# A change to a kernel

A Trainium2 kernel in raw Bass for eight cores. Each change is traced through the code before it is run; then its result is given, and at the end why.

## The inputs

From the reference program:

~~~python
kernel_name = 'mk_dlrm_tower_d1_rec_r8_92f896'
~~~

The reference program's inputs, by name, type and shape, before any split over the cores:

~~~text
dense_ctx: float32 [512, 16]
ids: int32 [512, 39]
tbl_0: float32 [125000, 16]
tbl_1: float32 [1000, 16]
tbl_2: float32 [1000, 16]
tbl_3: float32 [125000, 16]
tbl_4: float32 [125000, 16]
tbl_5: float32 [1000, 16]
tbl_6: float32 [1250, 16]
tbl_7: float32 [125000, 16]
tbl_8: float32 [12500, 16]
tbl_9: float32 [125000, 16]
tbl_10: float32 [125000, 16]
tbl_11: float32 [125000, 16]
tbl_12: float32 [125000, 16]
tbl_13: float32 [1000, 16]
tbl_14: float32 [125000, 16]
tbl_15: float32 [1250, 16]
tbl_16: float32 [1250, 16]
tbl_17: float32 [1250, 16]
tbl_18: float32 [1000, 16]
tbl_19: float32 [125000, 16]
tbl_20: float32 [12500, 16]
tbl_21: float32 [1250, 16]
tbl_22: float32 [1250, 16]
tbl_23: float32 [125000, 16]
tbl_24: float32 [12500, 16]
tbl_25: float32 [12500, 16]
tbl_26: float32 [1250, 16]
tbl_27: float32 [1250, 16]
tbl_28: float32 [1250, 16]
tbl_29: float32 [12500, 16]
tbl_30: float32 [1250, 16]
tbl_31: float32 [1000, 16]
tbl_32: float32 [1000, 16]
tbl_33: float32 [1250, 16]
tbl_34: float32 [125000, 16]
tbl_35: float32 [125000, 16]
tbl_36: float32 [1000, 16]
tbl_37: float32 [12500, 16]
tbl_38: float32 [1250, 16]
W_top1: float32 [272, 512]
b_top1: float32 [512]
W_top2: float32 [512, 256]
b_top2: float32 [256]
W_top3: float32 [256, 1]
L0_rec_W1: float32 [128, 39, 39]
L0_rec_b1: float32 [128]
L0_rec_W2: float32 [128, 128, 39]
L0_rec_b2: float32 [128]
~~~

## The kernel

This version passes the check below. Parts that the changes do not touch are left out, as marked.

~~~python
from contextlib import ExitStack
import concourse.bass as bass
from concourse import mybir
F32 = mybir.dt.float32
F32R = mybir.dt.float32r
I32 = mybir.dt.int32
ALU = mybir.AluOpType
ACT = mybir.ActivationFunctionType
AX = mybir.AxisListType
CORES = 8
P = 128
M = 39
D = 16
S = 128
BLOCK = 32
BLOCKS = P // BLOCK
BLOCK_ROWS = BLOCK // D
TILE_ROWS = P // D
REST_FIELDS = 8
TILES_IN_UNIT = 2
UNIT_ROWS = TILES_IN_UNIT * TILE_ROWS
UNIT_COLS = TILES_IN_UNIT * P
REST_COLS = TILES_IN_UNIT * REST_FIELDS
SHIFTS = (M + 1) // 2
PAIRS = SHIFTS * M
FULL_CHUNKS = PAIRS // P
REST = PAIRS - FULL_CHUNKS * P
PAIR_CHUNKS = FULL_CHUNKS + 1
QUADRANT = 32
RING_FIELDS = M + SHIFTS - 1
PIECES = [slice(0, 4), slice(4, PAIR_CHUNKS)]
FIRST_SHIFTS = slice(0, -(-PIECES[0].stop * P // M))
PRODUCTS = 3
PRODUCTS_BY = [1, 3]
REST_CHUNK = FULL_CHUNKS
HI_HI, LO_HI, HI_LO = [slice(i * QUADRANT, (i + 1) * QUADRANT) for i in range(3)]
FIELDS_IN_BANK = 4
BANKS = -(-M // FIELDS_IN_BANK)
SHORT = BANKS * FIELDS_IN_BANK - M
BANK = FIELDS_IN_BANK * S
OWNERS = ["SVSVSSVSVV", "SSVVSSSVVS", "SSVVSSSVVS", "SSVVSSSVVS",
          "SSVVSSSVVS", "SSVVSSSVVS", "SVSVSVSVSV", "SVSVSVSVSV"]
LAST_IN_FOLD = 1
RING = {"V": 3, "S": 3}
X2_RING = 4
# ... lines 46 to 48 left out
POOL_FIRST = [("rows", 0), ("rows", 1), ("rows", 2), ("w1", 0), ("w2", 0),
# ... lines 50 to 52 left out
V_SUMS = 2
TOTAL = slice(V_SUMS, V_SUMS + FIELDS_IN_BANK)
LAST_BANKS = slice(TOTAL.stop, TOTAL.stop + LAST_IN_FOLD * FIELDS_IN_BANK)
BEFORE = -1
PREPARED_AT = {
# ... lines 58 to 64 left out
LAYER1_AT = {1: [12, 13, 13, 14, 14], 2: [31, 32, 32, 33, 34], 3: [51, 52, 53, 54, 56]}
X1_AT, X1_LO_AT, X1_COPY_AT = {1: 14, 2: 34, 3: 55}, {1: 15, 2: 35, 3: 55}, {1: 18, 2: 36, 3: 59}
P1_AT = [4, 26, 45, 64]
FOLD_AT = [14, 26, 36, 46, 58, 66, 76]
SUM_AT = [24, 45, 47, 67, 67, 78]
WARM_UP, WARM_ON, WARM_ON2 = 45, 5, 1
WARM_LAST, WARM_P2 = 14, 3
def fields_of(bank, short=0):
    width = FIELDS_IN_BANK - (SHORT if bank == short else 0)
    first = FIELDS_IN_BANK * bank - (SHORT if bank > short else 0)
    return first, width
def after(engine, semaphore, value):
    if value > 0:
        engine.wait_ge(semaphore, value)
def build(nc, idx, table, ctx_t, w1_a, w1_b, w2_t, b2, ident, sel_rows,
          w_top1, b_top1, w_top2, b_top2, w_top3, out):
    B = out.shape[0]
    TILES = B // TILE_ROWS
    UNITS = TILES // TILES_IN_UNIT
    GATHERS = TILES * BLOCK_ROWS + UNITS
    N1, N2 = w_top1.shape[1], w_top2.shape[1]
    T1, T2 = N1 // P, N2 // P
    CTX = ctx_t.shape[0]
    LAST = TILES - 1
    owner = OWNERS
    short = [owner[t].index("V") if t < LAST else owner[t].rindex("V") for t in range(TILES)]
    banks_of = {o: [owner[t].count(o) for t in range(TILES)] for o in "VS"}
    steps_of = [banks_of["S"][t] - 1 - LAST_IN_FOLD if t == LAST else 3 for t in range(TILES)]
    def banks_until(o, t):
        return sum(banks_of[o][:t])
    def accs_before(t, bank):
        return sum(fields_of(n, short[t])[1] for n in range(bank) if owner[t][n] == "V")
    def accs_until(t):
        return sum(accs_before(before, BANKS) for before in range(t))
    def pool_until(t):
        return sum(steps_of[:t])
    def nth(t, bank):
        return owner[t][:bank].count(owner[t][bank])
    with ExitStack() as ctx:
        def sb(name, shape, dt=F32):
            return ctx.enter_context(nc.sbuf_tensor(name, shape, dt))
        def psum(name, shape, dt=F32):
            return ctx.enter_context(nc.psum_tensor(name, shape, dt))
        def sem(name):
            return ctx.enter_context(nc.semaphore(name))
        idx_in = sb("idx_in", [P, 2, GATHERS], I32)
        row_idx = sb("row_idx", [P, GATHERS], I32)
        ident_f = sb("ident_f", [P, P])
# ... lines 113 to 119 left out
        w2_hi = sb("w2_hi", [S, M * S], F32R)
        w2_lo = sb("w2_lo", [S, M * S], F32R)
        b2_rows = sb("b2_rows", [P, S])
        wt1 = sb("wt1", [P, 2, N1])
        wt1_ctx = sb("wt1_ctx", [CTX + 1, N1])
        wt2 = sb("wt2", [P, T1, N2])
        wt3 = sb("wt3", [P, T2])
        bt2 = sb("bt2", [P, T2])
        ctx_sb = sb("ctx_sb", [CTX + 1, B])
        gathered = sb("gathered", [P, GATHERS, D])
        both_rests = sb("both_rests", [P, UNITS, BLOCK])
# ... lines 131 to 138 left out
        scaled = [sb(f"scaled{i}", [P, max(banks_of["S"]), BANK]) for i in range(2)]
        pool_sum = sb("pool_sum", [P, 3, BANK])
        sums = [sb(f"sums{i}", [P, LAST_BANKS.stop, S]) for i in range(2)]
        x2_sum = [sb(f"x2_sum{i}", [P, S]) for i in range(2)]
        x2 = [sb(f"x2_{i}", [P, S]) for i in range(X2_RING)]
        p1_t = sb("p1_t", [S, B])
        p2_t = sb("p2_t", [S, B])
        h1 = sb("h1", [P, T1, B])
        h2 = sb("h2", [P, T2, B])
        y_row = sb("y_row", [1, B])
        y_banks = {o: psum(f"y_banks_{o}", [P, RING[o] * BANK]) for o in "VS"}
        y_bank = {o: [y_banks[o][:, i * BANK:(i + 1) * BANK] for i in range(RING[o])] for o in "VS"}
        turn_bank = psum("turn_bank", [P, BANK])
        x1_bank = psum("x1_bank", [P, BANK])
        p2_bank = x1_bank[:, UNIT_COLS:UNIT_COLS + B]
        v_banks, s_banks = sum(banks_of["V"]), sum(banks_of["S"])
        h1_bank = [bank[:, 0:T1 // 2 * B] for bank in (turn_bank, y_bank["V"][v_banks % RING["V"]])]
        h2_bank = [y_bank["S"][0], y_bank["S"][1]]
        row_bank = y_bank["S"][2]
        idx_loaded = sem("idx_loaded")
        sel_in = sem("sel_in")
        ident_in = sem("ident_in")
# ... lines 161 to 163 left out
        top_in = sem("top_in")
        out_sent = sem("out_sent")
# ... lines 166 to 189 left out
        acc_done = sem("acc_done")
        scaled_done = sem("scaled_done")
        pool_step = sem("pool_step")
        fold_step = sem("fold_step")
        p2_full = sem("p2_full")
        p2_done = sem("p2_done")
        h1_full = sem("h1_full")
        h1_act_done = sem("h1_act_done")
        h1_dve_done = sem("h1_dve_done")
        h2_full = sem("h2_full")
        h2_act_done = sem("h2_act_done")
        h2_dve_done = sem("h2_dve_done")
        row_full = sem("row_full")
        y_done = sem("y_done")
        TOP_DMAS = 7
        def w2_cols(c):
            first, _ = fields_of(c * W2_CHUNK_BANKS)
            last, width = fields_of((c + 1) * W2_CHUNK_BANKS - 1)
            return slice(first * S, (last + width) * S)
# ... lines 209 to 212 left out
        def split_w2_low(engine, c):
            return engine.tensor_tensor(w2_lo[:, w2_cols(c)], w2_f[:, w2_cols(c)], w2_hi[:, w2_cols(c)].bitcast(F32),
                                        ALU.subtract)
        def accs_by(n):
            t = next(t for t in range(TILES) if n < banks_until("V", t + 1))
            bank = [bank for bank in range(BANKS) if owner[t][bank] == "V"][n - banks_until("V", t)]
            return accs_until(t) + accs_before(t, bank + 1)
        def pieces_for(step, slot):
            return [(t, piece) for t, steps in PREPARED_AT.items()
                    for piece, at in enumerate(steps[step]) if at == slot]
        def units_for(table, slot):
            return [u for u, at in table.items() if at == slot]
# ... lines 225 to 228 left out
        def piece_of(t, piece):
            return t * len(PIECES) + piece + 1
        def tile_cols(t):
            k = t % TILES_IN_UNIT
            return slice(k * P, (k + 1) * P)
        block = ctx.enter_context(nc.Block())
        @block.sync
        def _(sp):
            sp.dma_start(idx_in[:], idx).then_inc(idx_loaded, 16)
            sp.dma_start(ident_f[:], ident).then_inc(ident_in, 16)
            sp.dma_start(w1_sum[:], w1_a).then_inc(w1_in, 16)
            sp.dma_start(w1_other[:], w1_b).then_inc(w1_in, 16)
            sp.dma_start(sel[:], sel_rows).then_inc(sel_in, 16)
            sp.dma_start(b2_rows[:], b2.rearrange("(a s) -> a s", a=1).broadcast_to([P, S])).then_inc(bias_in, 16)
            for c in range(W2_CHUNKS):
                for piece in range(W2_PIECES):
                    cols = w2_piece(c, piece)
                    sp.dma_start(w2_f[:, cols], w2_t[:, cols]).then_inc(w2_in[c], 16)
            sp.wait_ge(rows_in[LAST], 16 * BLOCK_ROWS)
            sp.dma_start(wt1[:], w_top1[0:2 * P, :].rearrange("(t p) n -> p t n", p=P)).then_inc(top_in, 16)
            sp.dma_start(wt1_ctx[0:CTX, :], w_top1[2 * P:2 * P + CTX, :]).then_inc(top_in, 16)
            sp.dma_start(wt2[:], w_top2.rearrange("(t p) n -> p t n", p=P)).then_inc(top_in, 16)
            sp.dma_start(wt3[:], w_top3).then_inc(top_in, 16)
            sp.dma_start(wt1_ctx[CTX:CTX + 1, :], b_top1.rearrange("(a n) -> a n", a=1)).then_inc(top_in, 16)
            sp.dma_start(bt2[:], b_top2).then_inc(top_in, 16)
            sp.wait_ge(ctx_ones_set, 1)
            sp.dma_start(ctx_sb[0:CTX, :], ctx_t).then_inc(top_in, 16)
            sp.wait_ge(y_done, 1)
            sp.dma_start(out.rearrange("b a -> a b"), y_row[:]).then_inc(out_sent, 16)
            sp.wait_ge(out_sent, 16)
        @block.gpsimd
        def _(pool):
            pool.wait_ge(idx_loaded, 16)
            nc.gpsimd.tensor_tensor(row_idx[:], idx_in[:, 0, :], idx_in[:, 1, :], ALU.add).then_inc(row_idx_done, 1)
            pool.wait_ge(row_idx_done, 1)
            def gather(n, arrived):
                nc.gpsimd.indirect_dma_start(
                    out=gathered[:, n, :], out_offset=None, in_=table,
                    in_offset=bass.IndirectOffsetOnAxis(ap=row_idx[:, n:n + 1], axis=0)).then_inc(arrived, 16)
            def gather_tile(t):
                if t % TILES_IN_UNIT == 0:
                    u = t // TILES_IN_UNIT
                    gather(TILES * BLOCK_ROWS + u, rest_in[u])
                for i in range(BLOCK_ROWS):
                    gather(t * BLOCK_ROWS + i, rows_in[t])
            for step, n in POOL_FIRST:
                if step == "rows":
                    gather_tile(n)
                elif step == "w1":
                    pool.wait_ge(w1_done, 1)
                    pool.wait_ge(w1_hi_done, 1)
                    nc.gpsimd.tensor_tensor(w1_lo[:], w1_sum[:, 0:FULL_CHUNKS, :],
                                            w1_hi[:, 0:FULL_CHUNKS, :].bitcast(F32), ALU.subtract).then_inc(w1_lo_done, 1)
                else:
                    pool.wait_ge(w2_hi_done, n + 1)
                    split_w2_low(nc.gpsimd, n).then_inc(w2_lo_done[n], 1)
            def add(to, one, other):
                nc.gpsimd.tensor_tensor(to, one, other, ALU.add).then_inc(pool_step, 1)
            for t in range(TILES):
                bank = scaled[t % 2]
                total = sums[t % 2][:, TOTAL, :].rearrange("p a s -> p (a s)")
                ready, step = banks_until("S", t), pool_until(t)
                if t == LAST:
                    added = banks_of["S"][t] - LAST_IN_FOLD
                    for n in range(1, added):
                        pool.wait_ge(scaled_done, ready + n + 1)
                        pool.wait_ge(pool_step, step + n - 1)
                        if n < added - 1:
                            add(pool_sum[:, 0], bank[:, 0] if n == 1 else pool_sum[:, 0], bank[:, n])
                        else:
                            pool.wait_ge(fold_step, (t - 2) * 2 + 1)
                            add(total, pool_sum[:, 0], bank[:, n])
                    continue
                pool.wait_ge(scaled_done, ready + 4)
                after(pool, pool_step, step)
                add(pool_sum[:, 0:2], bank[:, 0:2], bank[:, 2:4])
                pool.wait_ge(scaled_done, ready + banks_of["S"][t])
                pool.wait_ge(pool_step, step + 1)
                if banks_of["S"][t] == 6:
                    add(pool_sum[:, 0:2], pool_sum[:, 0:2], bank[:, 4:6])
                else:
                    add(pool_sum[:, 0], pool_sum[:, 0], bank[:, 4])
                pool.wait_ge(pool_step, step + 2)
                after(pool, fold_step, (t - 2) * 2 + 1)
                add(total, pool_sum[:, 0], pool_sum[:, 1])
                gathered_first = sum(step == "rows" for step, _ in POOL_FIRST)
                if t + gathered_first < TILES:
                    gather_tile(t + gathered_first)
        @block.tensor
        def _(pe):
            def turn(t, piece):
                pe.wait_ge(product_done, PRODUCTS * t + PRODUCTS_BY[piece])
                if t >= TILES_IN_UNIT:
                    pe.wait_ge(pair_lo_done, piece_of(t, piece) - 1)
                chunks = PIECES[piece]
                bank = pairs_bank(t, piece)
                for i, c in enumerate(range(chunks.start, chunks.stop)):
                    last = nc.tensor.transpose(bank[:, i * P:(i + 1) * P], prod[t % 2][:, c * P:(c + 1) * P],
                                               ident_f[:])
                last.then_inc(turned, 1)
# ... lines 329 to 333 left out
            def layer1(u, part, parts):
                pieces = (u + 1) * TILES_IN_UNIT * len(PIECES)
                if part == 0:
                    after(pe, x1_done, u)
                    after(pe, x1_lo_done, u)
                    pe.wait_ge(pair_hi_done, pieces - 1)
                per_part = -(-len(passes) // parts)
                for i in range(part * per_part, min((part + 1) * per_part, len(passes))):
                    if i == PIECES[1].start:
                        pe.wait_ge(pair_hi_done, pieces)
                    if u == 0 and i == FULL_CHUNKS:
                        pe.wait_ge(w1_lo_done, 2)
                    if i == len(hi_passes):
                        pe.wait_ge(pair_lo_done, pieces)
                    weights, pairs = passes[i]
                    last = nc.tensor.matmul(x1_bank[:, 0:UNIT_COLS], weights, pairs,
                                            start=(i == 0), stop=(i == len(passes) - 1))
                if part == parts - 1:
                    last.then_inc(x1_full, 1)
            def sum_over_d(t):
                pe.wait_ge(fold_step, 2 * (t + 1))
                at = SUM_AT[t] if t < len(SUM_AT) else TILES * BANKS
                read = 1 + sum(parts[0] < at for parts in LAYER1_AT.values())
                assert not any(parts[0] < at <= parts[-1] for parts in LAYER1_AT.values())
                pe.wait_ge(x1_done, read)
                pe.wait_ge(x1_lo_done, read)
                nc.tensor.matmul(p2_bank[:, t * TILE_ROWS:(t + 1) * TILE_ROWS], x2[t % X2_RING][:], sel[:, 0:TILE_ROWS],
                                 start=True, stop=True).then_inc(p2_full, 1)
            def tile(t):
                u = t // TILES_IN_UNIT
                pe.wait_ge(x1_hi_done, u + 1)
                hi, lo = x1_hi[u % 2][:, tile_cols(t)], x1_lo[u % 2][:, tile_cols(t)]
                for bank in range(BANKS):
                    slot = t * BANKS + bank
                    for other, piece in pieces_for("turn", slot):
                        turn(other, piece)
                    for unit, parts in LAYER1_AT.items():
                        for part, at in enumerate(parts):
                            if at == slot:
                                layer1(unit, part, len(parts))
                    for other, at in enumerate(SUM_AT):
                        if at == slot:
                            sum_over_d(other)
                    if t == 0 and bank % W2_CHUNK_BANKS == 0:
                        pe.wait_ge(w2_hi_done, bank // W2_CHUNK_BANKS + 1)
                        pe.wait_ge(w2_lo_done[bank // W2_CHUNK_BANKS], 1)
                    first, width = fields_of(bank, short[t])
                    cols = slice(first * S, (first + width) * S)
                    o = owner[t][bank]
                    n = banks_until(o, t) + nth(t, bank)
                    y = y_bank[o][n % RING[o]][:, 0:width * S]
                    if n >= RING[o]:
                        if o == "V":
                            pe.wait_ge(acc_done, accs_by(n - RING[o]))
                        else:
                            pe.wait_ge(scaled_done, n - RING[o] + 1)
                    nc.tensor.matmul(y, hi, w2_hi[:, cols], start=True, stop=False)
                    nc.tensor.matmul(y, hi, w2_lo[:, cols], start=False, stop=False)
                    if bank == 0:
                        pe.wait_ge(x1_lo_done, u + 1)
                    nc.tensor.matmul(y, lo, w2_hi[:, cols], start=False, stop=True).then_inc(y_full[o], 1)
            def h1_block(i):
                return h1_bank[i // (T1 // 2)][:, i % (T1 // 2) * B:(i % (T1 // 2) + 1) * B]
            def keep_warm(bank, count):
                for _ in range(count):
                    nc.tensor.transpose(bank[:, 0:P], ident_f[:], ident_f[:])
            pe.wait_ge(ident_in, 16)
            keep_warm(x1_bank, WARM_UP)
            turn(0, 0)
            turn(0, 1)
            keep_warm(x1_bank, WARM_ON)
            turn(1, 0)
            turn(1, 1)
            keep_warm(x1_bank, WARM_ON2)
            pe.wait_ge(w1_hi_done, 1)
            layer1(0, 0, 1)
            for t, piece in pieces_for("turn", BEFORE):
                turn(t, piece)
            pe.wait_ge(sel_in, 16)
            for t in range(TILES):
                tile(t)
            pe.wait_ge(top_in, 16 * TOP_DMAS)
            pe.wait_ge(p1_done, UNITS)
            pe.wait_ge(pair_lo_done, TILES * len(PIECES))
            pe.wait_ge(acc_done, accs_by(v_banks - RING["V"]))
            for i in range(T1):
                units = slice(i * P, (i + 1) * P)
# ... lines 421 to 423 left out
                                 skip_group_check=True)
            for t in range(len(SUM_AT), LAST):
                sum_over_d(t)
            keep_warm(x1_bank, WARM_LAST)
            sum_over_d(LAST)
            pe.wait_ge(scaled_done, s_banks)
            keep_warm(row_bank, WARM_P2)
            pe.wait_ge(p2_done, 1)
            for i in range(T1):
                last = nc.tensor.matmul(h1_block(i), wt1[:, 1, i * P:(i + 1) * P], p2_t[:], start=False,
                                        stop=((i + 1) % (T1 // 2) == 0), skip_group_check=True)
                if (i + 1) % (T1 // 2) == 0:
                    last.then_inc(h1_full, 1)
            for half, done in enumerate((h1_act_done, h1_dve_done)):
                pe.wait_ge(done, 1)
                for u in range(T2):
                    for i in range(half * T1 // 2, (half + 1) * T1 // 2):
                        last = nc.tensor.matmul(h2_bank[u][:, 0:B], wt2[:, i, u * P:(u + 1) * P], h1[:, i, :],
                                                start=(i == 0), stop=(i == T1 - 1), skip_group_check=True)
                    if half == 1:
                        last.then_inc(h2_full, 1)
            pe.wait_ge(h2_act_done, 1)
            pe.wait_ge(h2_dve_done, 1)
            for u in range(T2):
                last = nc.tensor.matmul(row_bank[0:1, 0:B], wt3[:, u:u + 1], h2[:, u, :],
                                        start=(u == 0), stop=(u == T2 - 1))
            last.then_inc(row_full, 1)
        @block.scalar
        def _(act):
            def split_w2(c):
                act.wait_ge(w2_in[c], 16 * W2_PIECES)
                nc.scalar.activation(w2_hi[:, w2_cols(c)], w2_f[:, w2_cols(c)], ACT.Copy).then_inc(w2_hi_done, 1)
            def pairs_high(t, piece):
                act.wait_ge(turned, piece_of(t, piece))
                after(act, x1_full, t // TILES_IN_UNIT)
                nc.scalar.activation(pair_hi[:, PIECES[piece], tile_cols(t)],
                                     pairs_bank(t, piece).rearrange("p (c n) -> p c n", n=P), ACT.Copy
                                     ).then_inc(pair_hi_done, 1)
            def x1_high(u):
                act.wait_ge(x1_full, u + 1)
                nc.scalar.activation(x1_hi[u % 2][:], x1_bank[:, 0:UNIT_COLS], ACT.Relu).then_inc(x1_hi_done, 1)
            def copy_x1(u):
                act.wait_ge(x1_lo_done, u + 1)
                after(act, p1_done, u - 1)
                nc.scalar.activation(x1[u % 2][:], x1_bank[:, 0:UNIT_COLS], ACT.Relu).then_inc(x1_done, 1)
            def tile(t):
                act.wait_ge(x0_done, t + 1)
                for bank in range(BANKS):
                    slot = t * BANKS + bank
                    for other, piece in pieces_for("high", slot):
                        pairs_high(other, piece)
                    for c in units_for(W2_HIGH_AT, slot):
                        split_w2(c)
                    for unit in units_for(X1_AT, slot):
                        x1_high(unit)
                    for unit in units_for(X1_COPY_AT, slot):
                        copy_x1(unit)
                    if t == 0 and bank == 2:
                        copy_x1(0)
                    if owner[t][bank] != "S":
                        continue
                    first, width = fields_of(bank, short[t])
                    own = nth(t, bank)
                    n = banks_until("S", t) + own
                    act.wait_ge(y_full["S"], n + 1)
                    if own == 0:
                        after(act, pool_step, pool_until(t - 1) - 1 if t >= 2 else 0)
                    to = scaled[t % 2][:, own]
                    if t == LAST and own >= banks_of["S"][t] - LAST_IN_FOLD:
                        at = LAST_BANKS.start + (own - banks_of["S"][t] + LAST_IN_FOLD) * FIELDS_IN_BANK
                        to = sums[t % 2][:, at:at + FIELDS_IN_BANK, :].rearrange("p a s -> p (a s)")
                    for f in range(width):
                        last = nc.scalar.activation(
                            to[:, f * S:(f + 1) * S], y_bank["S"][n % RING["S"]][:, f * S:(f + 1) * S],
                            ACT.Copy, scale=x0[:, t, first + f:first + f + 1])
                    last.then_inc(scaled_done, 1)
            act.wait_ge(w1_done, 1)
            nc.scalar.activation(w1_hi[:], w1_sum[:], ACT.Copy).then_inc(w1_hi_done, 1)
            split_w2(0)
            split_w2(1)
# ... lines 504 to 508 left out
            x1_high(0)
            for t in range(TILES):
                tile(t)
            act.wait_ge(h1_full, 1)
            nc.scalar.activation(h1[:, 0:T1 // 2, :].rearrange("p i b -> p (i b)"), h1_bank[0], ACT.Relu
                                 ).then_inc(h1_act_done, 1)
            act.wait_ge(h2_full, 1)
            nc.scalar.activation(h2[:, 0, :], h2_bank[0][:, 0:B], ACT.Relu, bias=bt2[:, 0:1]).then_inc(h2_act_done, 1)
        @block.vector
        def _(dve):
            def split_w2(c):
                dve.wait_ge(w2_hi_done, c + 1)
                split_w2_low(nc.vector, c).then_inc(w2_lo_done[c], 1)
            def place_x0(t):
                dve.wait_ge(rows_in[t], 16 * BLOCK_ROWS)
# ... lines 524 to 561 left out
                def twice(first):
                    return fields[:, first:first + REST].rearrange("p (a f) -> p a f", a=1).broadcast_to([P, 2, REST])
                nc.vector.tensor_tensor(more, twice(RING_FIELDS - REST), twice(M - REST), ALU.mult
                                        ).then_inc(product_done, 1)
            def pairs_low(t, piece):
# ... lines 567 to 571 left out
                if full.stop < PIECES[piece].stop:
                    rest = pair_hi[HI_LO, REST_CHUNK, tile_cols(t)]
                    last = nc.vector.tensor_tensor(rest, bank[HI_LO, REST_CHUNK - full.start], rest.bitcast(F32),
                                                   ALU.subtract)
                last.then_inc(pair_lo_done, 1)
            def split_x1(u):
                dve.wait_ge(x1_hi_done, u + 1)
                nc.vector.scalar_tensor_tensor(out=x1_lo[u % 2][:], in0=x1_bank[:, 0:UNIT_COLS], scalar=0.0,
                                               in1=x1_hi[u % 2][:].bitcast(F32), op0=ALU.max, op1=ALU.subtract
                                               ).then_inc(x1_lo_done, 1)
            def sum_x1(u):
                dve.wait_ge(x1_done, u + 1)
                nc.vector.tensor_reduce(p1_t[:, u * UNIT_ROWS:(u + 1) * UNIT_ROWS],
                                        x1[u % 2][:].rearrange("h (b d) -> h b d", d=D), AX.X, ALU.add
                                        ).then_inc(p1_done, 1)
            def sum_blocks(to, t, blocks):
                return nc.vector.tensor_reduce(to, sums[t % 2][:, blocks, :].rearrange("p a s -> p s a"), AX.X, ALU.add)
            def fold(t):
                dve.wait_ge(acc_done, accs_until(t + 1))
                dve.wait_ge(pool_step, pool_until(t + 1))
                blocks = slice(0, TOTAL.stop)
                if t == LAST and LAST_IN_FOLD:
                    dve.wait_ge(scaled_done, banks_until("S", t + 1))
                    blocks = slice(0, LAST_BANKS.stop)
                sum_blocks(x2_sum[t % 2][:], t, blocks).then_inc(fold_step, 1)
                dve.wait_ge(fold_step, 2 * t + 1)
                after(dve, p2_full, t - X2_RING + 1)
                nc.vector.tensor_scalar(x2[t % X2_RING][:], x2_sum[t % 2][:], 0.0, None, ALU.max).then_inc(fold_step, 1)
            def prepare(slot):
                for c in units_for(W2_LOW_AT, slot):
                    split_w2(c)
                for other, _ in pieces_for("x0", slot):
                    u = other // TILES_IN_UNIT
                    if u > 1 and other % TILES_IN_UNIT == 0:
                        turn_rest(u)
                        take_first_rest(u)
                        place_rest(u)
                    place_x0(other)
                    wrap_x0(other)
                for other, _ in pieces_for("product", slot):
                    multiply_pairs(other)
                for other, piece in pieces_for("low", slot):
                    pairs_low(other, piece)
            def tile(t):
                for bank in range(BANKS):
                    slot = t * BANKS + bank
                    if slot in P1_AT:
                        sum_x1(P1_AT.index(slot))
                    prepare(slot)
                    for unit in units_for(X1_LO_AT, slot):
                        split_x1(unit)
                    if slot in FOLD_AT:
                        fold(FOLD_AT.index(slot))
                    if owner[t][bank] != "V":
                        continue
                    first, width = fields_of(bank, short[t])
                    n = banks_until("V", t) + nth(t, bank)
                    dve.wait_ge(y_full["V"], n + 1)
                    for f in range(width):
                        own_step = accs_before(t, bank) + f
                        step = accs_until(t) + own_step
                        y = y_bank["V"][n % RING["V"]][:, f * S:(f + 1) * S]
                        x = x0[:, t, first + f:first + f + 1]
                        acc = sums[t % 2][:, own_step % V_SUMS, :]
                        after(dve, acc_done, step - 1)
                        if own_step == 0:
                            after(dve, fold_step, (t - 2) * 2 + 1)
                        if own_step == 1:
                            nc.vector.tensor_scalar(acc, y, x, None, ALU.mult).then_inc(acc_done, 1)
                        else:
                            start = own_step == 0
                            nc.vector.scalar_tensor_tensor(out=acc, in0=y, scalar=x, in1=b2_rows[:] if start else acc,
                                                           op0=ALU.mult, op1=ALU.add).then_inc(acc_done, 1)
            for i in range(2):
                nc.vector.memset(prod[i][:, PAIRS:PAIR_CHUNKS * P], 0.0).then_inc(pads_zeroed, 1)
            nc.vector.memset(ctx_sb[:], 1.0).then_inc(ctx_ones_set, 1)
            dve.wait_ge(pads_zeroed, 2)
            for i in range(2):
                for one in (PAIRS, PAIRS + QUADRANT):
                    last = nc.vector.memset(prod[i][:, one:one + 1], 1.0)
                last.then_inc(ones_set, 1)
            dve.wait_ge(w1_in, 32)
            nc.vector.tensor_tensor(w1_sum[:], w1_sum[:], w1_other[:], ALU.add).then_inc(w1_done, 1)
            turn_rest(0)
            take_first_rest(0)
# ... lines 657 to 675 left out
            dve.wait_ge(bias_in, 16)
            for t in range(TILES):
                tile(t)
            fold(LAST)
            dve.wait_ge(p2_full, TILES)
            nc.vector.tensor_copy(p2_t[:], p2_bank).then_inc(p2_done, 1)
            dve.wait_ge(h1_full, 2)
            nc.vector.tensor_scalar(h1[:, T1 // 2:T1, :].rearrange("p i b -> p (i b)"), h1_bank[1], 0.0, None, ALU.max
                                    ).then_inc(h1_dve_done, 1)
            dve.wait_ge(h2_full, T2)
            nc.vector.tensor_scalar(h2[:, 1, :], h2_bank[1][:, 0:B], bt2[:, 1:2], 0.0, ALU.add, ALU.max
                                    ).then_inc(h2_dve_done, 1)
            dve.wait_ge(row_full, 1)
            nc.vector.tensor_copy(y_row[:], row_bank[0:1, 0:B]).then_inc(y_done, 1)
def kernel(**inputs):
    import numpy as np
    import concourse.bacc as bacc
# ... lines 693 to 695 left out
    def dram(name, array, each=False):
        drams[name] = nc.dram_tensor(name, array.shape, mybir.dt.from_np(array.dtype), kind="ExternalInput").ap()
        if not each:
            shared[name] = array
# ... lines 700 to 709 left out
    two = some & (shift > 0)
    w1_a[some] = w1[here[some], there[some]]
    w1_b[two] = w1[there[two], here[two]]
    for rows in (HI_HI, LO_HI):
        w1_a[rows.start + REST, REST_CHUNK] = np.asarray(inputs["L0_rec_b1"])
    w2 = np.ascontiguousarray(np.transpose(np.asarray(inputs["L0_rec_W2"]), (1, 2, 0))).reshape(S, M * S)
    def columns(name):
        return np.ascontiguousarray(np.asarray(inputs[name]).reshape(-1, P).T)
    sel_rows = np.zeros((P, TILE_ROWS + BLOCK_ROWS), np.float32)
    for p in range(P):
        sel_rows[p, p // D] = 1
# ... lines 721 to 737 left out
    for core in range(CORES):
# ... lines 739 to 750 left out
    dram("w_top1", np.asarray(inputs["W_top1"]))
    dram("b_top1", np.asarray(inputs["b_top1"]))
    dram("w_top2", np.asarray(inputs["W_top2"]))
    dram("b_top2", columns("b_top2"))
    dram("w_top3", columns("W_top3"))
    out = nc.dram_tensor("out", (rows, 1), F32, kind="ExternalOutput").ap()
    build(nc, out=out, **drams)
    r = run_bass_kernel_spmd(nc, [{**shared, **own} for own in each], core_ids=list(range(CORES)))
    return np.concatenate([r.results[core]["out"] for core in range(CORES)])
~~~

## The check

Each version is built for the chip and then run in the instruction-level simulator with its race detector on. The run must end, and the outputs must be finite and agree with the reference within bounds. A version can fail by a data race, a semaphore race, a deadlock, NaN or inf, wrong values, a read of memory that it has not written, or a refusal by the build. The simulator fills memory that was never written with NaN and refuses most reads of bytes that still belong to an earlier tile. The race detector takes semaphore waits and drains, with what follows from them, as order. Queue order serves between TensorE's matmuls and transposes, except in the row-tile case below; on another engine it does not order a compute instruction's write after an earlier compute instruction's read, whatever the distance. It also counts as data races, when nothing orders them, two engines on one PSUM bank and 32-partition quadrant, reads included; two matmuls from different row tiles of one tiling mode into one bank and quadrant; and two Pool instructions in which different Q7 cores both read or both write the same 16 partitions, the cores being counted from each operand's start partition. A wait on an engine's compute instruction covers its earlier compute instructions. Most reads of SBUF or PSUM bytes last written under another tensor's name are refused, padding included.

## Change 1, to the kernel above

~~~diff
--- before.py
+++ after.py
@@ -39,7 +39,7 @@
 SHORT = BANKS * FIELDS_IN_BANK - M
 BANK = FIELDS_IN_BANK * S
 OWNERS = ["SVSVSSVSVV", "SSVVSSSVVS", "SSVVSSSVVS", "SSVVSSSVVS",
-          "SSVVSSSVVS", "SSVVSSSVVS", "SVSVSVSVSV", "SVSVSVSVSV"]
+          "SSVVSSSVVS", "SSVVSSSVVS", "SVSVSVSVSV", "VSVSVSVSVS"]
 LAST_IN_FOLD = 1
 RING = {"V": 3, "S": 3}
 X2_RING = 4
@@ -65,10 +65,14 @@
 LAYER1_AT = {1: [12, 13, 13, 14, 14], 2: [31, 32, 32, 33, 34], 3: [51, 52, 53, 54, 56]}
 X1_AT, X1_LO_AT, X1_COPY_AT = {1: 14, 2: 34, 3: 55}, {1: 15, 2: 35, 3: 55}, {1: 18, 2: 36, 3: 59}
 P1_AT = [4, 26, 45, 64]
-FOLD_AT = [14, 26, 36, 46, 58, 66, 76]
-SUM_AT = [24, 45, 47, 67, 67, 78]
+FOLD_STEPS = 3
+FOLD_AT = [14, 26, 36, 46, 57, 65, 75]
+RELU_AT = [18, 30, 39, 49, 62, 69, 79]
+SUM_AT = [24, 45, 47, 67, 67, 76]
+TOP_HIGH_AT = 59
+TOP_LOW_AFTER = 5
 WARM_UP, WARM_ON, WARM_ON2 = 45, 5, 1
-WARM_LAST, WARM_P2 = 14, 3
+WARM_LAST, WARM_P2 = 6, 2
 def fields_of(bank, short=0):
     width = FIELDS_IN_BANK - (SHORT if bank == short else 0)
     first = FIELDS_IN_BANK * bank - (SHORT if bank > short else 0)
@@ -83,11 +87,11 @@
     UNITS = TILES // TILES_IN_UNIT
     GATHERS = TILES * BLOCK_ROWS + UNITS
     N1, N2 = w_top1.shape[1], w_top2.shape[1]
-    T1, T2 = N1 // P, N2 // P
+    T1 = N1 // P
     CTX = ctx_t.shape[0]
     LAST = TILES - 1
     owner = OWNERS
-    short = [owner[t].index("V") if t < LAST else owner[t].rindex("V") for t in range(TILES)]
+    short = [owner[t].index("V") if t < LAST else owner[t].rindex("S") for t in range(TILES)]
     banks_of = {o: [owner[t].count(o) for t in range(TILES)] for o in "VS"}
     steps_of = [banks_of["S"][t] - 1 - LAST_IN_FOLD if t == LAST else 3 for t in range(TILES)]
     def banks_until(o, t):
@@ -123,8 +127,11 @@
         wt1 = sb("wt1", [P, 2, N1])
         wt1_ctx = sb("wt1_ctx", [CTX + 1, N1])
         wt2 = sb("wt2", [P, T1, N2])
-        wt3 = sb("wt3", [P, T2])
-        bt2 = sb("bt2", [P, T2])
+        wt2_hi = sb("wt2_hi", [P, T1, N2], F32R)
+        wt2_lo = sb("wt2_lo", [P, T1, N2], F32R)
+        wt3 = sb("wt3", [B, N2])
+        bt2 = sb("bt2", [1, N2])
+        ones_row = sb("ones_row", [1, B])
         ctx_sb = sb("ctx_sb", [CTX + 1, B])
         gathered = sb("gathered", [P, GATHERS, D])
         both_rests = sb("both_rests", [P, UNITS, BLOCK])
@@ -139,13 +146,17 @@
         scaled = [sb(f"scaled{i}", [P, max(banks_of["S"]), BANK]) for i in range(2)]
         pool_sum = sb("pool_sum", [P, 3, BANK])
         sums = [sb(f"sums{i}", [P, LAST_BANKS.stop, S]) for i in range(2)]
+        folded = [sb(f"folded{i}", [P, 3, S]) for i in range(2)]
         x2_sum = [sb(f"x2_sum{i}", [P, S]) for i in range(2)]
+        last_sums = sb("last_sums", [P, 4, S])
+        zero = sb("zero", [P, S])
         x2 = [sb(f"x2_{i}", [P, S]) for i in range(X2_RING)]
         p1_t = sb("p1_t", [S, B])
         p2_t = sb("p2_t", [S, B])
-        h1 = sb("h1", [P, T1, B])
-        h2 = sb("h2", [P, T2, B])
-        y_row = sb("y_row", [1, B])
+        h1_hi = sb("h1_hi", [P, T1, B], F32R)
+        h1_lo = sb("h1_lo", [P, T1, B], F32R)
+        y_terms = sb("y_terms", [B, N2])
+        y_col = sb("y_col", [B, 1])
         y_banks = {o: psum(f"y_banks_{o}", [P, RING[o] * BANK]) for o in "VS"}
         y_bank = {o: [y_banks[o][:, i * BANK:(i + 1) * BANK] for i in range(RING[o])] for o in "VS"}
         turn_bank = psum("turn_bank", [P, BANK])
@@ -153,8 +164,8 @@
         p2_bank = x1_bank[:, UNIT_COLS:UNIT_COLS + B]
         v_banks, s_banks = sum(banks_of["V"]), sum(banks_of["S"])
         h1_bank = [bank[:, 0:T1 // 2 * B] for bank in (turn_bank, y_bank["V"][v_banks % RING["V"]])]
-        h2_bank = [y_bank["S"][0], y_bank["S"][1]]
-        row_bank = y_bank["S"][2]
+        h2_bank = y_bank["S"][0][0:B, 0:N2]
+        warm_bank = y_bank["V"][(v_banks - 2) % RING["V"]][:, 0:UNIT_COLS]
         idx_loaded = sem("idx_loaded")
         sel_in = sem("sel_in")
         ident_in = sem("ident_in")
@@ -191,15 +202,16 @@
         scaled_done = sem("scaled_done")
         pool_step = sem("pool_step")
         fold_step = sem("fold_step")
+        x2_done = sem("x2_done")
+        zero_set = sem("zero_set")
+        top_hi_done = sem("top_hi_done")
+        top_lo_done = sem("top_lo_done")
         p2_full = sem("p2_full")
         p2_done = sem("p2_done")
         h1_full = sem("h1_full")
-        h1_act_done = sem("h1_act_done")
-        h1_dve_done = sem("h1_dve_done")
+        h1_hi_done = sem("h1_hi_done")
+        h1_lo_done = sem("h1_lo_done")
         h2_full = sem("h2_full")
-        h2_act_done = sem("h2_act_done")
-        h2_dve_done = sem("h2_dve_done")
-        row_full = sem("row_full")
         y_done = sem("y_done")
         TOP_DMAS = 7
         def w2_cols(c):
@@ -248,13 +260,13 @@
             sp.dma_start(wt1[:], w_top1[0:2 * P, :].rearrange("(t p) n -> p t n", p=P)).then_inc(top_in, 16)
             sp.dma_start(wt1_ctx[0:CTX, :], w_top1[2 * P:2 * P + CTX, :]).then_inc(top_in, 16)
             sp.dma_start(wt2[:], w_top2.rearrange("(t p) n -> p t n", p=P)).then_inc(top_in, 16)
-            sp.dma_start(wt3[:], w_top3).then_inc(top_in, 16)
+            sp.dma_start(wt3[:], w_top3.rearrange("n a -> a n").broadcast_to([B, N2])).then_inc(top_in, 16)
             sp.dma_start(wt1_ctx[CTX:CTX + 1, :], b_top1.rearrange("(a n) -> a n", a=1)).then_inc(top_in, 16)
-            sp.dma_start(bt2[:], b_top2).then_inc(top_in, 16)
+            sp.dma_start(bt2[:], b_top2.rearrange("(a n) -> a n", a=1)).then_inc(top_in, 16)
             sp.wait_ge(ctx_ones_set, 1)
             sp.dma_start(ctx_sb[0:CTX, :], ctx_t).then_inc(top_in, 16)
             sp.wait_ge(y_done, 1)
-            sp.dma_start(out.rearrange("b a -> a b"), y_row[:]).then_inc(out_sent, 16)
+            sp.dma_start(out, y_col[:]).then_inc(out_sent, 16)
             sp.wait_ge(out_sent, 16)
         @block.gpsimd
         def _(pool):
@@ -296,7 +308,7 @@
                         if n < added - 1:
                             add(pool_sum[:, 0], bank[:, 0] if n == 1 else pool_sum[:, 0], bank[:, n])
                         else:
-                            pool.wait_ge(fold_step, (t - 2) * 2 + 1)
+                            pool.wait_ge(fold_step, (t - 2) * FOLD_STEPS + 1)
                             add(total, pool_sum[:, 0], bank[:, n])
                     continue
                 pool.wait_ge(scaled_done, ready + 4)
@@ -309,8 +321,12 @@
                 else:
                     add(pool_sum[:, 0], pool_sum[:, 0], bank[:, 4])
                 pool.wait_ge(pool_step, step + 2)
-                after(pool, fold_step, (t - 2) * 2 + 1)
+                after(pool, fold_step, (t - 2) * FOLD_STEPS + 1)
                 add(total, pool_sum[:, 0], pool_sum[:, 1])
+                if t == TOP_LOW_AFTER:
+                    pool.wait_ge(top_hi_done, 1)
+                    nc.gpsimd.tensor_tensor(wt2_lo[:], wt2[:], wt2_hi[:].bitcast(F32), ALU.subtract
+                                            ).then_inc(top_lo_done, 1)
                 gathered_first = sum(step == "rows" for step, _ in POOL_FIRST)
                 if t + gathered_first < TILES:
                     gather_tile(t + gathered_first)
@@ -351,7 +367,7 @@
                 if part == parts - 1:
                     last.then_inc(x1_full, 1)
             def sum_over_d(t):
-                pe.wait_ge(fold_step, 2 * (t + 1))
+                pe.wait_ge(x2_done, t + 1)
                 at = SUM_AT[t] if t < len(SUM_AT) else TILES * BANKS
                 read = 1 + sum(parts[0] < at for parts in LAYER1_AT.values())
                 assert not any(parts[0] < at <= parts[-1] for parts in LAYER1_AT.values())
@@ -394,17 +410,21 @@
                     nc.tensor.matmul(y, lo, w2_hi[:, cols], start=False, stop=True).then_inc(y_full[o], 1)
             def h1_block(i):
                 return h1_bank[i // (T1 // 2)][:, i % (T1 // 2) * B:(i % (T1 // 2) + 1) * B]
-            def keep_warm(bank, count):
+            def keep_warm(count):
                 for _ in range(count):
-                    nc.tensor.transpose(bank[:, 0:P], ident_f[:], ident_f[:])
+                    nc.tensor.transpose(x1_bank[:, 0:P], ident_f[:], ident_f[:])
+            def stay_warm(count):
+                for _ in range(count):
+                    nc.tensor.matmul(warm_bank, w2_hi[:, 0:P], w2_hi[:, 0:UNIT_COLS],
+                                     start=True, stop=True)
             pe.wait_ge(ident_in, 16)
-            keep_warm(x1_bank, WARM_UP)
+            keep_warm(WARM_UP)
             turn(0, 0)
             turn(0, 1)
-            keep_warm(x1_bank, WARM_ON)
+            keep_warm(WARM_ON)
             turn(1, 0)
             turn(1, 1)
-            keep_warm(x1_bank, WARM_ON2)
+            keep_warm(WARM_ON2)
             pe.wait_ge(w1_hi_done, 1)
             layer1(0, 0, 1)
             for t, piece in pieces_for("turn", BEFORE):
@@ -424,30 +444,32 @@
                                  skip_group_check=True)
             for t in range(len(SUM_AT), LAST):
                 sum_over_d(t)
-            keep_warm(x1_bank, WARM_LAST)
+            pe.wait_ge(acc_done, accs_by(v_banks - 2))
+            stay_warm(WARM_LAST)
+            pe.wait_ge(scaled_done, s_banks)
+            pe.wait_ge(zero_set, 2)
+            nc.tensor.matmul(h2_bank, ones_row[:], bt2[:], start=True, stop=False, skip_group_check=True)
             sum_over_d(LAST)
-            pe.wait_ge(scaled_done, s_banks)
-            keep_warm(row_bank, WARM_P2)
+            stay_warm(WARM_P2)
             pe.wait_ge(p2_done, 1)
             for i in range(T1):
                 last = nc.tensor.matmul(h1_block(i), wt1[:, 1, i * P:(i + 1) * P], p2_t[:], start=False,
                                         stop=((i + 1) % (T1 // 2) == 0), skip_group_check=True)
                 if (i + 1) % (T1 // 2) == 0:
                     last.then_inc(h1_full, 1)
-            for half, done in enumerate((h1_act_done, h1_dve_done)):
-                pe.wait_ge(done, 1)
-                for u in range(T2):
-                    for i in range(half * T1 // 2, (half + 1) * T1 // 2):
-                        last = nc.tensor.matmul(h2_bank[u][:, 0:B], wt2[:, i, u * P:(u + 1) * P], h1[:, i, :],
-                                                start=(i == 0), stop=(i == T1 - 1), skip_group_check=True)
-                    if half == 1:
-                        last.then_inc(h2_full, 1)
-            pe.wait_ge(h2_act_done, 1)
-            pe.wait_ge(h2_dve_done, 1)
-            for u in range(T2):
-                last = nc.tensor.matmul(row_bank[0:1, 0:B], wt3[:, u:u + 1], h2[:, u, :],
-                                        start=(u == 0), stop=(u == T2 - 1))
-            last.then_inc(row_full, 1)
+            pe.wait_ge(top_lo_done, 1)
+            for half in range(2):
+                pe.wait_ge(h1_hi_done, half + 1)
+                for i in range(half * T1 // 2, (half + 1) * T1 // 2):
+                    nc.tensor.matmul(h2_bank, h1_hi[:, i, :], wt2_hi[:, i, :], start=False, stop=False,
+                                     skip_group_check=True)
+                    nc.tensor.matmul(h2_bank, h1_hi[:, i, :], wt2_lo[:, i, :], start=False, stop=False,
+                                     skip_group_check=True)
+            pe.wait_ge(h1_lo_done, 2)
+            for i in range(T1):
+                last = nc.tensor.matmul(h2_bank, h1_lo[:, i, :], wt2_hi[:, i, :], start=False, stop=(i == T1 - 1),
+                                        skip_group_check=True)
+            last.then_inc(h2_full, 1)
         @block.scalar
         def _(act):
             def split_w2(c):
@@ -466,6 +488,10 @@
                 act.wait_ge(x1_lo_done, u + 1)
                 after(act, p1_done, u - 1)
                 nc.scalar.activation(x1[u % 2][:], x1_bank[:, 0:UNIT_COLS], ACT.Relu).then_inc(x1_done, 1)
+            def relu_x2(t):
+                act.wait_ge(fold_step, FOLD_STEPS * (t + 1))
+                after(act, p2_full, t - X2_RING + 1)
+                nc.scalar.activation(x2[t % X2_RING][:], x2_sum[t % 2][:], ACT.Relu).then_inc(x2_done, 1)
             def tile(t):
                 act.wait_ge(x0_done, t + 1)
                 for bank in range(BANKS):
@@ -480,6 +506,11 @@
                         copy_x1(unit)
                     if t == 0 and bank == 2:
                         copy_x1(0)
+                    if slot in RELU_AT:
+                        relu_x2(RELU_AT.index(slot))
+                    if slot == TOP_HIGH_AT:
+                        act.wait_ge(top_in, 16 * TOP_DMAS)
+                        nc.scalar.activation(wt2_hi[:], wt2[:], ACT.Copy).then_inc(top_hi_done, 1)
                     if owner[t][bank] != "S":
                         continue
                     first, width = fields_of(bank, short[t])
@@ -509,11 +540,11 @@
             x1_high(0)
             for t in range(TILES):
                 tile(t)
-            act.wait_ge(h1_full, 1)
-            nc.scalar.activation(h1[:, 0:T1 // 2, :].rearrange("p i b -> p (i b)"), h1_bank[0], ACT.Relu
-                                 ).then_inc(h1_act_done, 1)
-            act.wait_ge(h2_full, 1)
-            nc.scalar.activation(h2[:, 0, :], h2_bank[0][:, 0:B], ACT.Relu, bias=bt2[:, 0:1]).then_inc(h2_act_done, 1)
+            for half in range(2):
+                act.wait_ge(h1_full, half + 1)
+                blocks = slice(half * T1 // 2, (half + 1) * T1 // 2)
+                nc.scalar.activation(h1_hi[:, blocks, :].rearrange("p i b -> p (i b)"), h1_bank[half], ACT.Relu
+                                     ).then_inc(h1_hi_done, 1)
         @block.vector
         def _(dve):
             def split_w2(c):
@@ -584,19 +615,43 @@
                 nc.vector.tensor_reduce(p1_t[:, u * UNIT_ROWS:(u + 1) * UNIT_ROWS],
                                         x1[u % 2][:].rearrange("h (b d) -> h b d", d=D), AX.X, ALU.add
                                         ).then_inc(p1_done, 1)
-            def sum_blocks(to, t, blocks):
-                return nc.vector.tensor_reduce(to, sums[t % 2][:, blocks, :].rearrange("p a s -> p s a"), AX.X, ALU.add)
-            def fold(t):
-                dve.wait_ge(acc_done, accs_until(t + 1))
-                dve.wait_ge(pool_step, pool_until(t + 1))
-                blocks = slice(0, TOTAL.stop)
-                if t == LAST and LAST_IN_FOLD:
-                    dve.wait_ge(scaled_done, banks_until("S", t + 1))
-                    blocks = slice(0, LAST_BANKS.stop)
-                sum_blocks(x2_sum[t % 2][:], t, blocks).then_inc(fold_step, 1)
-                dve.wait_ge(fold_step, 2 * t + 1)
-                after(dve, p2_full, t - X2_RING + 1)
-                nc.vector.tensor_scalar(x2[t % X2_RING][:], x2_sum[t % 2][:], 0.0, None, ALU.max).then_inc(fold_step, 1)
+            def add(to, one, other):
+                return nc.vector.tensor_tensor(to, one, other, ALU.add)
+            def fold(t, step):
+                done = FOLD_STEPS * t + step
+                if step == 0:
+                    dve.wait_ge(acc_done, accs_until(t + 1))
+                    dve.wait_ge(pool_step, pool_until(t + 1))
+                    add(folded[t % 2][:], sums[t % 2][:, 0:3, :], sums[t % 2][:, 3:6, :]).then_inc(fold_step, 1)
+                elif step == 1:
+                    dve.wait_ge(fold_step, done)
+                    add(folded[t % 2][:, 0, :], folded[t % 2][:, 0, :], folded[t % 2][:, 1, :]).then_inc(fold_step, 1)
+                else:
+                    dve.wait_ge(fold_step, done)
+                    after(dve, x2_done, t - 1)
+                    add(x2_sum[t % 2][:], folded[t % 2][:, 0, :], folded[t % 2][:, 2, :]).then_inc(fold_step, 1)
+            def fold_last():
+                done = FOLD_STEPS * LAST
+                every = sums[LAST % 2]
+                accs, total = every[:, 0:V_SUMS, :], every[:, TOTAL, :]
+                ends = every[:, LAST_BANKS, :]
+                one, two = last_sums[:, 0:2, :], last_sums[:, 2:4, :]
+                dve.wait_ge(acc_done, accs_until(TILES))
+                dve.wait_ge(scaled_done, s_banks)
+                add(one, accs, ends[:, 0:2, :]).then_inc(fold_step, 1)
+                dve.wait_ge(fold_step, done + 1)
+                add(one[:, 0, :], one[:, 0, :], ends[:, 2, :]).then_inc(fold_step, 1)
+                dve.wait_ge(pool_step, pool_until(TILES))
+                add(two, total[:, 0:2, :], total[:, 2:4, :]).then_inc(fold_step, 1)
+                dve.wait_ge(fold_step, done + 3)
+                add(two, one, two).then_inc(fold_step, 1)
+                dve.wait_ge(fold_step, done + 4)
+                add(x2_sum[LAST % 2][:], two[:, 0, :], two[:, 1, :]).then_inc(fold_step, 1)
+                dve.wait_ge(fold_step, done + 5)
+                after(dve, p2_full, LAST - X2_RING + 1)
+                dve.wait_ge(zero_set, 1)
+                nc.vector.tensor_tensor(x2[LAST % X2_RING][:], x2_sum[LAST % 2][:], zero[:], ALU.max
+                                        ).then_inc(x2_done, 1)
             def prepare(slot):
                 for c in units_for(W2_LOW_AT, slot):
                     split_w2(c)
@@ -620,8 +675,9 @@
                     prepare(slot)
                     for unit in units_for(X1_LO_AT, slot):
                         split_x1(unit)
-                    if slot in FOLD_AT:
-                        fold(FOLD_AT.index(slot))
+                    for step in range(FOLD_STEPS):
+                        if slot - step in FOLD_AT:
+                            fold(FOLD_AT.index(slot - step), step)
                     if owner[t][bank] != "V":
                         continue
                     first, width = fields_of(bank, short[t])
@@ -635,7 +691,7 @@
                         acc = sums[t % 2][:, own_step % V_SUMS, :]
                         after(dve, acc_done, step - 1)
                         if own_step == 0:
-                            after(dve, fold_step, (t - 2) * 2 + 1)
+                            after(dve, fold_step, (t - 2) * FOLD_STEPS + 1)
                         if own_step == 1:
                             nc.vector.tensor_scalar(acc, y, x, None, ALU.mult).then_inc(acc_done, 1)
                         else:
@@ -645,6 +701,8 @@
             for i in range(2):
                 nc.vector.memset(prod[i][:, PAIRS:PAIR_CHUNKS * P], 0.0).then_inc(pads_zeroed, 1)
             nc.vector.memset(ctx_sb[:], 1.0).then_inc(ctx_ones_set, 1)
+            nc.vector.memset(zero[:], 0.0).then_inc(zero_set, 1)
+            nc.vector.memset(ones_row[:], 1.0).then_inc(zero_set, 1)
             dve.wait_ge(pads_zeroed, 2)
             for i in range(2):
                 for one in (PAIRS, PAIRS + QUADRANT):
@@ -676,17 +734,20 @@
             dve.wait_ge(bias_in, 16)
             for t in range(TILES):
                 tile(t)
-            fold(LAST)
+            fold_last()
             dve.wait_ge(p2_full, TILES)
             nc.vector.tensor_copy(p2_t[:], p2_bank).then_inc(p2_done, 1)
-            dve.wait_ge(h1_full, 2)
-            nc.vector.tensor_scalar(h1[:, T1 // 2:T1, :].rearrange("p i b -> p (i b)"), h1_bank[1], 0.0, None, ALU.max
-                                    ).then_inc(h1_dve_done, 1)
-            dve.wait_ge(h2_full, T2)
-            nc.vector.tensor_scalar(h2[:, 1, :], h2_bank[1][:, 0:B], bt2[:, 1:2], 0.0, ALU.add, ALU.max
-                                    ).then_inc(h2_dve_done, 1)
-            dve.wait_ge(row_full, 1)
-            nc.vector.tensor_copy(y_row[:], row_bank[0:1, 0:B]).then_inc(y_done, 1)
+            for half in range(2):
+                dve.wait_ge(h1_hi_done, half + 1)
+                blocks = slice(half * T1 // 2, (half + 1) * T1 // 2)
+                nc.vector.scalar_tensor_tensor(
+                    out=h1_lo[:, blocks, :].rearrange("p i b -> p (i b)"), in0=h1_bank[half], scalar=0.0,
+                    in1=h1_hi[:, blocks, :].rearrange("p i b -> p (i b)").bitcast(F32), op0=ALU.max, op1=ALU.subtract
+                ).then_inc(h1_lo_done, 1)
+            dve.wait_ge(h2_full, 1)
+            dve.wait_ge(top_in, 16 * TOP_DMAS)
+            nc.vector.scalar_tensor_tensor(out=y_terms[:], in0=h2_bank, scalar=0.0, in1=wt3[:], op0=ALU.max,
+                                           op1=ALU.mult, accum_out=y_col[:]).then_inc(y_done, 1)
 def kernel(**inputs):
     import numpy as np
     import concourse.bacc as bacc
@@ -713,8 +774,6 @@
     for rows in (HI_HI, LO_HI):
         w1_a[rows.start + REST, REST_CHUNK] = np.asarray(inputs["L0_rec_b1"])
     w2 = np.ascontiguousarray(np.transpose(np.asarray(inputs["L0_rec_W2"]), (1, 2, 0))).reshape(S, M * S)
-    def columns(name):
-        return np.ascontiguousarray(np.asarray(inputs[name]).reshape(-1, P).T)
     sel_rows = np.zeros((P, TILE_ROWS + BLOCK_ROWS), np.float32)
     for p in range(P):
         sel_rows[p, p // D] = 1
@@ -751,8 +810,8 @@
     dram("w_top1", np.asarray(inputs["W_top1"]))
     dram("b_top1", np.asarray(inputs["b_top1"]))
     dram("w_top2", np.asarray(inputs["W_top2"]))
-    dram("b_top2", columns("b_top2"))
-    dram("w_top3", columns("W_top3"))
+    dram("b_top2", np.asarray(inputs["b_top2"]))
+    dram("w_top3", np.asarray(inputs["W_top3"]))
     out = nc.dram_tensor("out", (rows, 1), F32, kind="ExternalOutput").ap()
     build(nc, out=out, **drams)
     r = run_bass_kernel_spmd(nc, [{**shared, **own} for own in each], core_ids=list(range(CORES)))
~~~

### Trace

1. The hunks, in order.
 - OWNERS row 7 becomes "VSVSVSVSVS".
 - Slot tables, FOLD_STEPS and warm counts change; T2 goes; `short` on the last tile is the last S.
 - New SBUF: wt2_hi/lo, wt3 [B,N2], bt2 [1,N2], ones_row, folded, last_sums, zero, h1_hi/lo, y_terms, y_col.
 - h2_bank is S bank 0, rows 0:B; warm_bank is a V bank.
 - New semaphores: x2_done, zero_set, top_hi_done, top_lo_done, h1_hi_done, h1_lo_done.
 - SP loads wt3 broadcast and bt2 as a row; the output goes from y_col.
 - Pool uses the new fold counts and makes wt2_lo.
 - PE: x2_done wait, warm matmuls, bias matmul, three-pass layer 2.
 - ACT: relu_x2, wt2_hi, both h1_hi halves.
 - DVE: three-step fold, fold_last, memsets, h1_lo, fused last product.
 - Host: `columns` goes.

2. Counts. Eight owner rows give TILES=8, B=64. S banks are 5,6,6,6,6,6,5,5 = 45; V banks are 5,4,4,4,4,4,5,5 = 35. Row 7 keeps 5 and 5. `short[7]` is 9, so bank 9 starts at field 36 with width 3, and the V banks carry 20 fields. ACT's own=4 writes sums[1] blocks 6,7,8. Does the fold read unwritten block 9? fold_last reads `ends[:, 0:2, :]` and `ends[:, 2, :]`, which are 6,7,8 only.

3. Ordinary fold. Blocks 0:3 plus 3:6 give three partials, then 0+1, then +2: all six blocks once. Steps land at slots 14,15,16 for t=0, 46,47,48 for t=3, and 75,76,77 for t=6, all below 80, so fold_step reaches 21. Could fold(t,0) overwrite folded[t%2] while fold(t-2,2) reads? For t=3 the reader increments to 6, and fold(2,1) waited for 7 on DVE before fold(3,0) was issued. Ordered.

4. x2_sum has an ACT reader now. fold(2,2) waits x2_done ≥ 1, after relu_x2(0); fold(6,2) waits 5, after relu_x2(4). relu_x2(t) waits fold_step 3(t+1). For x2's ring, relu_x2(4) waits p2_full 1 and relu_x2(6) waits 3. Those bytes are free.

5. sums reuse. DVE own_step 0 and Pool's total write wait `(t - 2) * FOLD_STEPS + 1`. For t=2 that is 1, fold(0,0) at slot 14; t=6 wants 13 from slot 57; t=7 wants 16 from slot 65, before slot 70. Each number names the instruction that reads all six blocks.

6. x2_done has two incrementers, ACT (7) and DVE (1). Can DVE's replace ACT's seventh for PE's wait at 7? fold_last first waits scaled_done 45. The 45th is at ACT slot 79, and relu_x2(6), also at slot 79, precedes it in program order; a wait on that increment covers it. DVE's is always the eighth. No semaphore race.

7. fold_last.
 - `one` → 22, wait 22; one[0]+=ends[2] → 23.
 - `two` → 24, wait 24, which also covers 23.
 - two=one+two → 25, wait 25; x2_sum → 26, wait 26.
 - Pool's 24 steps are awaited before total is read.
 - x2_sum[1]'s reader relu_x2(5) is covered by scaled_done 45; x2[3] by p2_full 4.
 - zero_set 1 is the zero memset, first of two on the same queue.
 The sum is 2+3+4 blocks, complete.

8. Is there a cycle among the new waits? ACT slot 18 waits DVE slot 16, which needs from ACT only earlier work. ACT 30/39/49/62/69/79 wait DVE 28/38/48/59/67/77. PE 24/45/47/67/67/76 wait relus at ACT 18/30/39/49/62/69, and their banks are already issued on PE. PE's sums keep clear of the layer1 spans, so the assert holds. The printed slots of these new waits point backwards; some slots of PREPARED_AT are not printed.

9. ACT slot 59 waits top_in 112. SP sends 7 DMAs (six weights/biases, bt2 among them, before ctx_ones_set's wait, plus ctx_sb). SP waits for tile 7's rows, which Pool gathers after t=4 or earlier, since at least three tiles are gathered first. Tile 4's scales end at slot 49, and Pool there needs only fold_step 7 (slot 36). Pool's top_hi_done wait comes after t=5 adds, which themselves need slot 59. No cycle. wt2_lo is all SBUF on GpSimd, every operand starting at partition 0.

10. PSUM at the end. h1_bank[1] is V ring 35%3=2, last used by bank 32; PE waits accs_by(32). warm_bank is 33%3=0, and `accs_by(v_banks - 2)` is bank 33. Bank 34, still being read by DVE, is ring 1. Warm output is never read. h2_bank is S0; scaled_done 45 ends every ACT read of S. p2_bank sits in x1_bank, and the last warm matmuls no longer touch x1_bank while DVE copies it.

11. h2 accumulation. ones_row [1,64] with bt2 [1,256] gives [64,256] at start=True: 1024 bytes per partition, within one bank. Per the Trainium skill on PSUM, `first_mm` clears that bank on quadrants 0 and 1 and sets 256 columns; every later pass has start=False and adds. Warm and sum matmuls between use other banks. K=1 and K=128 both start at row 0, so no different row position arises, and PE order serves. top_in and zero_set 2 were awaited. hi·hi, hi·lo and lo·hi form the product with each h1 and top_lo semaphore awaited.

12. h1 readers. ACT reads half 0 after h1_full 1 while PE writes V2, a different bank. DVE reads half 0 after h1_hi_done 1 while ACT may read half 1: turn_bank against V2. DVE then waits 2. Does each instruction have one PSUM tensor? in1 is h1_hi in SBUF, legal by the skill's PSUM page.

13. Last product: in0 PSUM [64,256], in1 wt3 SBUF [64,256], max 0 then multiply, accum_out y_col [64,1]. h2_full and top_in are awaited, and y_done follows. That accum_out adds is not stated by the skill for this op; the page does list accumulator output. wt3's source row is contiguous, and out is (rows,1) against y_col [64,1].

14. Slot 70 is now V. Is x0 for tile 7 ordered before DVE reads it? y_full comes from PE after x1, which depends on DVE's product_done for that tile, made from its fields; wrap_x0 and multiply_pairs are partly unprinted. The wait chain supplies order.

15. Space: w2 59,904, scaled 24,576, the other large buffers around 70–85 KB, and roughly 18–29 KB added stays below 208 KiB by more than 5 KiB.

16. Nothing found fails. The riskiest new access is DVE joining x2_done and x2_sum beside ACT; `dve.wait_ge(scaled_done, s_banks)` closes it. What remains is builder acceptance of the 64-column F32R stationary and accum_out. The forecast is a pass.

Verdict before the run: it passes the check (chance of passing: 88 in 100).

### Result

The version passed the check. It also gave the right result on a Trainium2 chip.

## Why change 1 passed

A near version failed with a data race:

~~~text
PsumBankConflict: PSUM bank conflict (core 0): DVE READ(x1_bank) and the earlier PE WRITE(x1_bank) both use PSUM bank 7, partitions 0-31, and nothing orders them: the earlier instruction is PE instruction #448 and engine DVE is only synchronized with PE instructions through #446.
Prior Instruction I-865 :  PE Matmult out=[dt.float32@x1_bank_set:[[512, 128], [1, 256]]] in=[dt.float32r@w2_hi_set:[[4992, 128], [1, 256]], dt.float32r@w2_hi_set:[[4992, 128], [1, 128]]] start_tensor_calc=True stop_tensor_calc=True tile_size=(128, 128) tile_position=(0, 0) 
[cut]
~~~

From that version to this one:

~~~diff
--- before.py
+++ after.py
@@ -166,4 +166,5 @@
         h1_bank = [bank[:, 0:T1 // 2 * B] for bank in (turn_bank, y_bank["V"][v_banks % RING["V"]])]
         h2_bank = y_bank["S"][0][0:B, 0:N2]
+        warm_bank = y_bank["V"][(v_banks - 2) % RING["V"]][:, 0:UNIT_COLS]
         idx_loaded = sem("idx_loaded")
         sel_in = sem("sel_in")
@@ -415,5 +416,5 @@
             def stay_warm(count):
                 for _ in range(count):
-                    nc.tensor.matmul(x1_bank[:, 0:UNIT_COLS], w2_hi[:, 0:P], w2_hi[:, 0:UNIT_COLS],
+                    nc.tensor.matmul(warm_bank, w2_hi[:, 0:P], w2_hi[:, 0:UNIT_COLS],
                                      start=True, stop=True)
             pe.wait_ge(ident_in, 16)
@@ -444,4 +445,5 @@
             for t in range(len(SUM_AT), LAST):
                 sum_over_d(t)
+            pe.wait_ge(acc_done, accs_by(v_banks - 2))
             stay_warm(WARM_LAST)
             pe.wait_ge(scaled_done, s_banks)
~~~

The riskiest place is the end of the PE queue. `stay_warm(WARM_P2)` is issued right after `sum_over_d(LAST)`, whose `p2_full` increment releases `nc.vector.tensor_copy(p2_t[:], p2_bank)`, and `p2_bank` is a slice of `x1_bank`.

The near version's warm matmuls wrote `x1_bank[:, 0:UNIT_COLS]`. DVE's order reached PE #446, likely that last sum, while #448 is likely the second of the two warm matmuls. Columns 0:256 and 256:320 are disjoint, yet they share bank 7. The deciding rule is in the check and in the Trainium skill's PSUM page: two engines on one bank and quadrant need an order, reads included, whatever the columns.

Here `nc.tensor.matmul(warm_bank, ...)` keeps PE off that bank. With 35 V banks, `(v_banks - 2) % RING["V"]` is 33 % 3 = 0. `pe.wait_ge(acc_done, accs_by(v_banks - 2))` ends DVE's reads of bank 33. Bank 34, which DVE may still be reading, is ring 1, and `h1_bank[1]` is ring 2. That wait repeats an order that already holds: before the warm matmuls, `sum_over_d(6)` waits for `x2_done` 7, and `relu_x2(6)` gives that count only after `fold_step` 21, which DVE raises at slot 77, after its reads of bank 33 at slot 76.

The trace in hindsight. The forecast was right. Step 10 decided it: it placed the warm writes in V ring 0 and separated them from DVE's copy of `x1_bank`. One wording there is false: "no longer touch x1_bank while DVE copies it". The kernel before the change did not touch it then either. Its warm transposes after `sum_over_d(LAST)` used `row_bank`, and the 14 on `x1_bank` came before that sum.

Step 16 named `x2_done` and `x2_sum` as the riskiest access; the near failure lay in step 10's bank.

Step 14 leaned on partly unprinted `wrap_x0` and `multiply_pairs`. Step 15's totals for the other buffers were estimates. The pass settles the build's acceptance of the 64-column F32R stationary and `accum_out`, and the chip's result was right.

To carry over. When warm-up matmuls are added or moved behind a matmul whose semaphore releases another engine's PSUM read, check that they write a different bank, and that a wait ends every earlier reader of their new bank.
